# A change to a kernel

A Trainium2 kernel in raw Bass. Each change is traced through the code before it is run; then its result is given, and at the end why.

## The inputs

The reference program's inputs, by name, type and shape:

~~~text
x: float32 [4, 256, 256]
ctx_512: float32 [4, 256, 64]
mask_SxS2_bk1: bool [256, 256]
mask_BxS2_bf0: bool [4, 256]
L0_attn_wq: float32 [256, 2048]
L0_attn_wk: float32 [256, 512]
L0_attn_wv: float32 [256, 512]
L0_attn_wo: float32 [2048, 256]
L0_xattn_Wq: float32 [64, 64]
L0_xattn_bq: float32 [64]
L0_xattn_Wk: float32 [64, 64]
L0_xattn_bk: float32 [64]
L0_ffn_weight: float32 [256, 256]
L0_ffn_scale: float32 [256]
L0_ffn_expert_masks: float32 [32, 256, 256]
L0_ffn_router_w: float32 [32, 256]
~~~

## The kernel

This version passes the check below. Parts that the changes do not touch are left out, as marked.

~~~python
import concourse.bass as bass
from concourse import mybir
from contextlib import ExitStack
B, S, H = 4, 256, 256
NH, NG, D = 16, 4, 128
HG = NH // NG
CHUNK, NCH, TOPK = 32, 8, 4
E_N = 32
CTX = 64
P = 128
KC = H // P
TT = S // P
NT = B * TT
STEPS = NG * 2
NA = NT - TT
EXTRA = NA - 1
SEGS = EXTRA + E_N
ROW = 264
# ... lines 19 to 24 left out
USES = {0: ["K", "Q", "V0", "V1"], 1: ["Q"], 2: ["K", "Q"], 3: ["Q"],
        4: ["K", "Q"], 5: ["Q"], 6: ["K", "Q"], 7: ["Q"]}
USE0 = {l: sum(len(USES[m]) for m in range(l)) for l in range(9)}
ROPE0 = {l: sum(u in ("K", "Q") for m in range(l) for u in USES[m]) for l in range(9)}
N_USE, N_ROPE, PRE = USE0[8], ROPE0[8], 3
SLICES = ["K", "Q0", "V", "Q1", "O0", "Q2", "Q3", "O1", "O2", "O3"]
LATE_HI = {0: 6, 1: 7, 2: 8, 3: 9}
# ... lines 32 to 43 stand in the diff
    ALU, ACT, AX = mybir.AluOpType, mybir.ActivationFunctionType, mybir.AxisListType
    with ExitStack() as ctx:
        def sb(name, shape, dt=fp32):
            return ctx.enter_context(nc.sbuf_tensor(name, shape, dt))
        def pb(name, shape, dt=fp32):
            return ctx.enter_context(nc.psum_tensor(name, shape, dt))
        def sem(name):
            return ctx.enter_context(nc.semaphore(name))
        experts = sb("experts", [P, E_N, KC, H], fp16)
        exp_flat = experts[:, :, :, :].rearrange("p e k o -> p (e k o)")
        spill = sb("spill", [P, 2048])
        early = sb("early", [P, 3072])
# ... lines 56 to 61 left out
        rows = sb("rows", [P, NT, ROW])
        xscore = sb("xscore", [P, NT, ROW])
        xnrow = sb("xnrow", [P, TT, H])
        xnT_hi = sb("xnT_hi", [P, KC, S], f32r)
        xnT_lo = sb("xnT_lo", [P, KC, S], f32r)
        qs = sb("qs", [P, 2, 2, 2, S])
        qt, swap = qs[:, 0], qs[:, 1]
        kt = sb("kt", [P, 2, S + NCH])
        values = sb("values", [P, TT, NG * D])
        pp = sb("pp", [P, 4, 384])
# ... lines 72 to 74 left out
        tab_sb = sb("tab_sb", [P, 4, S])
        cos_sb, sin_sb, cosq_sb, sinq_sb = (tab_sb[:, i] for i in range(4))
        con_all = sb("con_all", [P, 256 + P])
        con, id_sb = con_all[:, 0:256], con_all[:, 256:256 + P]
        id_bf = sb("id_bf", [P, P], bf16)
        ct_bf = sb("ct_bf", [P, 3, P], bf16)
        cau_bf, tri_bf = ct_bf[:, 0], ct_bf[:, 1:3]
# ... lines 82 to 88 stand in the diff
        last_yT = sb("last_yT", [P, 2, TT, P])
        last_y = sb("last_y", [P, TT, H])
        last_oh = sb("last_oh", [P, TT * E_N], bf16)
        smask_sb = sb("smask_sb", [P, TT, S], u8)
        kmask_sb = sb("kmask_sb", [P, B, S], u8)
# ... lines 94 to 98 left out
        iota_s = ffn_sb[:, KC * (H + E_N):KC * (H + E_N) + S]
        tern = ffn_sb[:, 0:KC * H].rearrange("p (k o) -> p k o", k=KC)
        rw_sb = ffn_sb[:, KC * H:KC * (H + E_N)].rearrange("p (k e) -> p k e", k=KC)
        tern_flat = tern[:, :, :].rearrange("p k o -> p (k o)")
        tern_h = sb("tern_h", [P, KC * H], fp16)
        fs_sb = sb("fs_sb", [P, H])
# ... lines 105 to 111 stand in the diff
        idxx = sb("idxx", [P, TT, 8], u32)
        xqk = setup_in[:, 1024:3072].rearrange("p (a n) -> p a n", a=2)
        oh = xnrow[:, 0, 0:NA * E_N // 2].bitcast(bf16)
# ... lines 115 to 127 stand in the diff
        bound = con[:, 144:151]
        eps2, neg_half2 = con[:, 176:178], con[:, 178:180]
        token = con[:, 160:168]
# ... lines 131 to 145 left out
        exp_q = small[:, 240:240 + NA]
        edge_e = small[:, 248:248 + EXTRA]
        place = small[:, 256:256 + NA]
        tile_f = small[:, 264:264 + E_N]
        rw_sum = small[:, 304:336]
# ... lines 151 to 153 left out
        banks = pb("banks", [P, 8, 512])
        proj = banks[:, 0:2]
        sc = banks[:, 2:6]
        ot = banks[:, 6]
# ... lines 158 to 165 stand in the diff
        normed_rows_ready, xnT_in_bank, xnT_hi_ready, xnT_lo_ready = sem("normed_rows_ready"), sem("xnT_in_bank"), sem("xnT_hi_ready"), sem("xnT_lo_ready")
        proj_filled, proj_read_by_act, proj_read_by_dve = sem("proj_filled"), sem("proj_read_by_act"), sem("proj_read_by_dve")
        sin_part_ready, rotation_done, chunk_sums_ready = sem("sin_part_ready"), sem("rotation_done"), sem("chunk_sums_ready")
        recips_ready = sem("recips_ready")
        scores_ready, row_min_ready, exp_ready, probs_ready = sem("scores_ready"), sem("row_min_ready"), sem("exp_ready"), sem("probs_ready")
        probsT_in_bank, probsT_ready = sem("probsT_in_bank"), sem("probsT_ready")
        product_in_bank, oT_hi_ready, oT_lo_ready, output_added = sem("product_in_bank"), sem("oT_hi_ready"), sem("oT_lo_ready"), sem("output_added")
        dve_softmax, dve_ternary, dve_norm, dve_post = sem("dve_softmax"), sem("dve_ternary"), sem("dve_norm"), sem("dve_post")
        x1_ready, x1_normed, x2_ready, cross_scored = sem("x1_ready"), sem("x1_normed"), sem("x2_ready"), sem("cross_scored")
        cross_max_ready, cross_exp_ready, x2_normed, x2T_in_bank = sem("cross_max_ready"), sem("cross_exp_ready"), sem("x2_normed"), sem("x2T_in_bank")
        x2T_ready = sem("x2T_ready")
        top_found, top_indexed = sem("top_found"), sem("top_indexed")
        logits_in_bank, logits_read, expert_ready, logit_exp_ready = sem("logits_in_bank"), sem("logits_read"), sem("expert_ready"), sem("logit_exp_ready")
        row_facts_ready, unit_ready = sem("row_facts_ready"), sem("unit_ready")
        x_rest_loaded, consts_loaded, tables_loaded, ffn_loaded = sem("x_rest_loaded"), sem("consts_loaded"), sem("tables_loaded"), sem("ffn_loaded")
        causal_loaded = sem("causal_loaded")
        mask_bias_ready, pace = sem("mask_bias_ready"), sem("pace")
        var_eps_ready, var_eps2_ready = sem("var_eps_ready"), sem("var_eps2_ready")
        stats_ready, rstd_ready, stats2_ready, rstd2_ready = sem("stats_ready"), sem("rstd_ready"), sem("stats2_ready"), sem("rstd2_ready")
        key_masks_loaded, experts_ready = sem("key_masks_loaded"), sem("experts_ready")
# ... lines 186 to 193 stand in the diff
        def use(b, l, name):
            return PRE + N_USE * b + USE0[l] + USES[l].index(name)
        def bank(l, name):
            return (PRE + USE0[l] + USES[l].index(name)) % 2
        def rope(b, l, name):
            return PRE + N_ROPE * b + ROPE0[l] + (0 if name == "K" or l % 2 else 1)
# ... lines 200 to 202 left out
        def batches(eng, body):
# ... lines 204 to 206 left out
            body(B - 1, False, True)
        def w(name, part):
            t = w_hi if part == 0 else w_lo
            return t[:, SLICES.index(name), :]
        PARTS = ((0, 0), (0, 1), (1, 0))
        def load_seg(engine, table, a, b, top):
# ... lines 213 to 220 stand in the diff
            copy(dst, src).then_inc(done, 1)
        block = ctx.enter_context(nc.Block())
        def read_back(eng, m):
            eng.dma_start(xscore[:, 2 * m:2 * m + 2, :], scratch[2 * m * P:2 * (m + 1) * P].rearrange("(i p) n -> p i n", p=P)).then_inc(back[m], 16)
        @block.sync
        def _(sp):
# ... lines 227 to 232 left out
            sp.dma_start(rows[:, 0:TT, 0:H], xr[:, 0:TT]).then_inc(x0_loaded, 16)
            load_w(0)
            load_w(1)
            sp.dma_start(tab_sb[:, :, :].rearrange("p a s -> p (a s)"), tables).then_inc(tables_loaded, 16)
            for i in range(2, len(SLICES)):
                load_w(i)
                if i == 3:
                    sp.dma_start(rows[:, TT:NT, 0:H], xr[:, TT:NT]).then_inc(x_rest_loaded, 16)
            sp.wait_ge(tl["scattered"], 16 * NA)
            for m in range(NA // 2):
                read_back(sp, m)
            sp.wait_ge(lb["scattered"], 16 * TT)
            sp.dma_start(xscore[:, NA:NT, :], scratch[NA * P:NT * P].rearrange("(i p) n -> p i n", p=P)).then_inc(lb["back"], 16)
            sp.wait_ge(lb["back"], 16)
        @block.gpsimd
        def _(pool):
            def inverse_std(mv_, rstd_, s_in, n, s_out, s_add):
                pool.wait_ge(s_in, n)
                nc.gpsimd.tensor_tensor(rstd_, mv_[:, :, 1], eps2, ALU.add).then_inc(s_add, 1)
# ... lines 252 to 273 left out
            def load_masks(i):
                pool.wait_ge(w_lo_ready, i + 1)
                pool.dma_start(experts[:, 4 * i:4 * i + 4].rearrange("p e k o -> p (e k o)"),
                               masks[:, 4 * i * KC * H:4 * (i + 1) * KC * H]).then_inc(masks_loaded, 16)
            load_masks(0)
            load_masks(1)
            def body(b, first, last):
                for l in range(STEPS):
# ... lines 282 to 301 left out
                    if last and l == 2:
                        inverse_std(mv2, rstd2, stats2_ready, 2 * (b - 1) + 2, rstd2_ready, var_eps2_ready)
                    if l == 0:
                        pool.wait_ge(masks_loaded, 32 * (b + 1))
                    if first and l == 0:
                        pool.wait_ge(dve_ternary, 4)
                    for m in ((), (4, 5))[l == 5] if last and l in (4, 5) else (l,):
                        e_ap = experts[:, bass.ds(b * STEPS + m, 1), :, :].rearrange("p a k o -> p (a k o)")
                        nc.gpsimd.tensor_tensor(e_ap, e_ap, tern_h[:, :], ALU.mult).then_inc(experts_ready, 1)
                    if l == 3 and not last:
                        inverse_std(mv, rstd, stats_ready, b + 2, rstd_ready, var_eps_ready)
                    if not first and l in ((1,) if last else (1, 4)):
# ... lines 314 to 316 left out
            def scatters(i0, i1):
                pool.wait_ge(tl["places"], 1)
                for i in range(i0, i1):
                    nc.gpsimd.indirect_dma_start(scratch, bass.IndirectOffsetOnAxis(slot_u[:, i:i + 1], 0),
# ... lines 321 to 326 stand in the diff
                n_.then_inc(tl["normed"], 1)
            def cross_scores(p):
                pool.wait_ge(x1_normed, p + 1)
                if isinstance(p, int) and p == 0:
                    pool.wait_ge(setup_by_act, 8)
                nc.gpsimd.tensor_tensor(post[:, :, :], post[:, :, :], xscore[:, bass.ds(TT * p, TT), 0:S], ALU.mult).then_inc(cross_scored, 1)
                pool.wait_ge(cross_scored, 2 * p + 1)
                pool.wait_ge(mask_bias_ready, 2 * p + 2)
                nc.gpsimd.tensor_tensor(post[:, :, :], post[:, :, :], bias_x[:, :, :], ALU.add).then_inc(cross_scored, 1)
# ... lines 336 to 341 left out
            for i in range(NA, NT):
                nc.gpsimd.indirect_dma_start(scratch, bass.IndirectOffsetOnAxis(slot_u[:, i:i + 1], 0),
                                             rows[:, i, :], None).then_inc(lb["scattered"], 16)
            pool.wait_ge(tl["tokens"], 1)
            for i in range(NT):
                pool.wait_ge(tl["finished"], i + 1)
                nc.gpsimd.indirect_dma_start(out, bass.IndirectOffsetOnAxis(tok_u[:, i:i + 1], 0),
                                             xscore[:, i, 0:H], None).then_inc(tl["written"], 16)
            pool.wait_ge(tl["written"], 16 * NT)
        @block.scalar
        def _(act):
# ... lines 353 to 355 left out
            def split_hi(i):
                act.wait_ge(weight_loaded[i], 16)
                nc.scalar.activation(w_hi[:, i, :], raw[SLICES[i]], ACT.Copy).then_inc(w_hi_ready, 1)
            def copy_ot(dst, s_):
                nc.scalar.activation(dst, ot[:, :], ACT.Copy).then_inc(s_, 1)
            def halves(i, r, n_, bk, width):
                act.wait_ge(proj_filled, n_ + 1)
                need(act, rotation_done, r - 1)
                src = proj[:, bk, 0:width * S].rearrange("p (h s) -> p h s", h=width)
# ... lines 365 to 387 left out
            def body(b, first, last):
                for l in range(STEPS):
# ... lines 390 to 402 left out
                    if not (first and l == 0):
# ... lines 404 to 406 left out
                        nc.scalar.activation(pT[:, :, :], sc[:, 2 * qq:2 * qq + 2, 0:384], ACT.Copy).then_inc(probsT_ready, 1)
# ... lines 408 to 433 left out
                    if l == 0:
                        for i, name in enumerate(("V0", "V1")):
                            act.wait_ge(proj_filled, use(b, 0, name) + 1)
                            nc.scalar.activation(values[:, i, :], proj[:, bank(0, name), :], ACT.Copy).then_inc(proj_read_by_act, 1)
                    if last and l == AT_LOGITS:
# ... lines 439 to 448 stand in the diff
                    late = isinstance(p, int) and p >= B - 2
                    for t in range(TT):
                        i = nc.scalar.activation(post[:, t, :], post[:, t, :], ACT.Exp, bias=xnm[:, t:t + 1],
                                                 scale=rstd2[:, t:t + 1] if late else 1.0, accum_out=xsum[:, t:t + 1])
                    i.then_inc(cross_exp_ready, 1)
                if l == 6:
                    act.wait_ge(x2T_in_bank, p + 1)
                    nc.scalar.activation(post[:, :, :].rearrange("p k s -> p (k s)"), x2T[:, :], ACT.Copy).then_inc(x2T_ready, 1)
                if l == 7:
                    act.wait_ge(expert_ready, p + 1)
                    for t in range(TT):
                        i = nc.scalar.activation(logit[:, t, :], logit[:, t, :], ACT.Exp, bias=lnm[:, t:t + 1],
                                                 scale=rstd2[:, t:t + 1] if isinstance(p, int) and p == LAST else 1.0, accum_out=lsum[:, t:t + 1])
# ... lines 462 to 469 stand in the diff
            sorted_hi(0)
            act.wait_ge(probsT_in_bank, V)
            act.wait_ge(product_in_bank, V - 1)
            nc.scalar.activation(pT[:, :, :], sc[:, 2:4, 0:384], ACT.Copy).then_inc(probsT_ready, 1)
# ... lines 474 to 480 left out
            act.wait_ge(x2_normed, B)
            nc.scalar.activation(last_rows[:, :, 0, :], last_y[:, :, :], ACT.Copy, scale=XN_UNIT).then_inc(lb["rows_hi"], 1)
            post_act(LAST, 7)
            act.wait_ge(lb["x_in_bank"], 1)
            act.wait_ge(lb["cleared"], 1)
            copy_last_x(lambda to, src: nc.scalar.activation(to, src, ACT.Copy), 0, lb["x_copied"])
        @block.vector
        def _(dve):
            def tt(out_, a, b_, op):
                return nc.vector.tensor_tensor(out_, a, b_, op)
            def carrier():
                dve.sem_inc(pace, 1)
            class Chain:
                def __init__(self, s, per):
                    self.s, self.per, self.base, self.n = s, per, 0, 0
                def at(self, base):
# ... lines 497 to 581 left out
            def softmax_max(v, l):
# ... lines 583 to 585 left out
                dve.wait_ge(scores_ready, v + 1)
# ... lines 587 to 592 left out
                mark = s2[:, :, MARK0:MARK0 + 16]
# ... lines 594 to 598 left out
                for h in range(2):
                    view = s2[:, h, P:384].rearrange("p (n c) -> p n c", c=CHUNK)
                    nc.vector.tensor_tensor_reduce(out=view, in0=view, in1=selb[:, h].unsqueeze(2).to_broadcast([P, NCH, CHUNK]),
                                                       scale=1.0, scalar=3.0e38, op0=ALU.add, op1=ALU.min, accum_out=nm[q][:, 2 + h:3 + h]).then_inc(row_min_ready, 1)
# ... lines 603 to 605 left out
            def ot_lo(v1):
                dve.wait_ge(oT_hi_ready, v1 + 1)
                tt(oT_lo[:, :, :].rearrange("p k s -> p (k s)"), ot[:, :], oT_hi[:, :, :].rearrange("p k s -> p (k s)").bitcast(fp32),
                   ALU.subtract).then_inc(oT_lo_ready, 1)
            def body(b, first, last):
                for l in range(STEPS):
                    v = b * STEPS + l
# ... lines 613 to 629 stand in the diff
                                if name == "K":
                                    g = (l // 2 + 1) % NG
                                    times_cos(use(b, l, name), bank(l, name), 1, kt[:, g % 2:g % 2 + 1, 0:S])
# ... lines 633 to 664 left out
                    if last and l == AT_LOGITS:
                        take_logits(b - 1, proj[:, bank(4, "K"), :])
                        post_dve(b - 1, 7)
                        one_hot()
                    if last and l == AT_TABLES:
                        sort_tables()
# ... lines 671 to 678 stand in the diff
                dve.wait_ge(logit_exp_ready, p + 1)
                nc.vector.tensor_scalar(lsum, lsum, XN_UNIT, None, ALU.mult).then_inc(unit_ready, 1)
                dve.wait_ge(unit_ready, p + 1)
                nc.vector.reciprocal(rows[:, bass.ds(TT * p, TT), 257:258].rearrange("p t a -> p (t a)"), lsum).then_inc(row_facts_ready, 1)
            def centre_logits():
                dve.wait_ge(logits_in_bank, B)
                dve.wait_ge(stats2_ready, 2 * B)
                dve.wait_ge(lb["rw_sum"], 1)
# ... lines 687 to 695 left out
            def post_dve(p, l):
                base = p * POST_N
                r2 = rows[:, bass.ds(TT * p, TT), 0:H]
                if l == 1:
                    dve.wait_ge(output_added, STEPS * (p + 1))
                    tt(r2, r2, y[:, :, :], ALU.add).then_inc(x1_ready, 1)
# ... lines 702 to 704 left out
                if l == 0:
                    if isinstance(p, int) and p == 0 or not isinstance(p, int):
                        dve.wait_ge(key_masks_loaded, 32)
                    tt(bias_x[:, :, :], smask_sb[:, :, :], kmask_sb[:, bass.ds(p, 1), :].to_broadcast([P, TT, S]), ALU.max).then_inc(mask_bias_ready, 1)
# ... lines 709 to 752 left out
                if l == 7:
# ... lines 754 to 766 left out
                    nc.vector.tensor_scalar(rows[:, bass.ds(TT * p, TT), 256:257].rearrange("p t a -> p (t a)"), idxx[:, :, 0],
                                            float(E_N - 1), None, ALU.min).then_inc(expert_ready, 1)
# ... lines 769 to 776 left out
            ends = run3[:, :, NA - 1]
            def one_hot():
# ... lines 779 to 781 left out
                dve.wait_ge(expert_ready, B - 1)
                tt(oh3, rows[:, 0:NA, 256].unsqueeze(2).to_broadcast([P, NA, E_N]), iota_e.unsqueeze(1).to_broadcast([P, NA, E_N]),
                   ALU.is_equal).then_inc(tl["onehot"], 1)
            def sort_places():
                top_weight(B - 2)
                tc.wait()
                dve.wait_ge(tl["counts"], 1)
                n = NA * E_N
                tc(nc.vector.tensor_tensor_scan(run[:, 0:n], ot[:, 0:n], zero_row, 0.0, ALU.add, ALU.add))
                i = tt(place_w[:, 0:n], ot[:, n:2 * n], run[:, 0:n], ALU.add)
                tc.count(i)
                dve.wait_ge(tl["chain"], tc.n)
                dve.sem_inc(tl["ranked"], 1)
# ... lines 795 to 805 stand in the diff
                tc.count(nc.vector.scalar_tensor_tensor(edge_c, ends.unsqueeze(1).to_broadcast([P, EXTRA, E_N]), 0.0,
                                                        bound[:, 0:EXTRA].unsqueeze(2).to_broadcast([P, EXTRA, E_N]), ALU.add, ALU.is_lt))
                tc(nc.vector.scalar_tensor_tensor(tile_c, bound[:, 0:EXTRA].unsqueeze(1).to_broadcast([P, E_N - 1, EXTRA]), 0.0,
# ... lines 809 to 875 stand in the diff
            tt(last_oh.rearrange("p (e i) -> p i e", i=TT), rows[:, NA:NT, 256].unsqueeze(2).to_broadcast([P, TT, E_N]),
               iota_e.unsqueeze(1).to_broadcast([P, TT, E_N]), ALU.is_equal).then_inc(lb["onehot"], 1)
            dve.wait_ge(lb["rows_hi"], 1)
            nc.vector.scalar_tensor_tensor(last_rows[:, :, 1, :], last_y[:, :, :], XN_UNIT, last_rows[:, :, 0, :],
                                           ALU.mult, ALU.subtract).then_inc(lb["rows_lo"], 1)
            dve.wait_ge(lb["counts"], 1)
            lc(nc.vector.tensor_tensor_scan(last_run, ot[:, 0:TT * E_N], zero_row[:, 0:TT * E_N], 0.0, ALU.add, ALU.add))
            dve.wait_ge(lb["counts"], 2)
# ... lines 884 to 886 left out
            for t in range(TT):
                nc.vector.tensor_scalar(perm[:, t, :], iota_s, last_place[:, t:t + 1], None, ALU.is_equal).then_inc(lb["perm"], 1)
# ... lines 889 to 891 left out
            lc.count(nc.vector.tensor_reduce(last_edge, last_low, AX.X, ALU.add))
            lc(nc.vector.scalar_tensor_tensor(last_i[:, 1:E_N], last_ends[:, 0:E_N - 1], 2.0, last_start[:, 1:E_N], ALU.mult, ALU.add))
            nc.vector.tensor_copy(last_i[:, E_N:E_N + 1], last_edge).then_inc(lb["tables"], 1)
            top_weight(LAST)
            dve.wait_ge(row_facts_ready, B)
            nc.vector.tensor_scalar(slot_u[:, NA:NT], last_place, float(NA * P), None, ALU.add).then_inc(lb["slots"], 1)
# ... lines 898 to 917 stand in the diff
            spare = [sc[:, 2, :], sc[:, 3, :], y[:, :, :].rearrange("p t n -> p (t n)"), ot[:, :]]
            def transposes(src, bank_):
                for t in range(TT):
                    for kc in range(KC):
                        i = nc.tensor.transpose(bank_[:, kc * S + t * P:kc * S + (t + 1) * P], src[:, t, kc * P:(kc + 1) * P], id_sb[:, :])
# ... lines 923 to 930 left out
            transposes(xnrow, ot).then_inc(xnT_in_bank, 1)
# ... lines 932 to 1018 left out
            def body(b, first, last):
                for l in range(STEPS):
# ... lines 1021 to 1056 left out
                    if l == 5 and not last:
                        pe.wait_ge(normed_rows_ready, b + 2)
                        pe.wait_ge(proj_read_by_act, use(b, 6, "K") - 1)
                        pe.wait_ge(proj_read_by_dve, dve_seen(use(b, 6, "K"), b, 6, "K"))
                        transposes(xnrow, proj[:, bank(6, "K"), :]).then_inc(xnT_in_bank, 1)
# ... lines 1062 to 1069 left out
                    if last and l == AT_LOGITS:
                        pe.wait_ge(x2_normed, b)
                        pe.wait_ge(proj_read_by_act, use(b, 4, "K") - 1)
                        pe.wait_ge(proj_read_by_dve, dve_seen(use(b, 4, "K"), b, 4, "K"))
                        transposes(post, proj[:, bank(4, "K"), :]).then_inc(x2T_in_bank, 1)
                    if not (first and l == 0):
                        if not first and not last and l == 7:
                            pe.wait_ge(logits_read, b + 1)
                        if last and l == AT_COUNTS:
                            pe.wait_ge(tl["ranked"], 1)
                        if l == 1:
                            pe.wait_ge(proj_read_by_act, use(b, 0, "V1") + 1)
                        weigh(v - 1, ((l - 1) % STEPS) // 2)
                    if last and l == AT_LOGITS:
                        pe.wait_ge(x2T_ready, b)
                        token_logits(proj[:, bank(4, "K"), :])
# ... lines 1086 to 1095 stand in the diff
                    if first and l == 7:
                        pe.wait_ge(w_lo_ready, len(SLICES))
                    if l == 0:
# ... lines 1099 to 1118 left out
            def sort_counts(v):
                n = NA * E_N
                pe.wait_ge(tl["onehot"], 1)
                pe.wait_ge(oT_hi_ready, v)
                pe.wait_ge(oT_lo_ready, v)
                mm(ot[:, 0:n], tri_bf[:, 1], oh, start=True, stop=True)
                mm(ot[:, n:2 * n], tri_bf[:, 0], oh, start=True, stop=True).then_inc(tl["counts"], 1)
            def router_sums():
                pe.wait_ge(lb["ones"], 1)
                pe.wait_ge(proj_read_by_act, PRE + N_USE * LAST + USE0[5])
                pe.wait_ge(proj_read_by_dve, PRE + N_ROPE * LAST + ROPE0[5])
# ... lines 1130 to 1232 stand in the diff
    import numpy as np
    import concourse.bacc as bacc
    from concourse.bass_utils import run_bass_kernel_spmd
# ... lines 1236 to 1280 left out
~~~

## The check

Each version is built for the chip and then run in the instruction-level simulator with its race detector on. The run must end, and the outputs must be finite and agree with the reference within bounds. A version can fail by a data race, a semaphore race, a deadlock, NaN or inf, wrong values, a read of memory that it has not written, or a refusal by the build. The simulator fills memory that was never written with NaN and refuses most reads of bytes that still belong to an earlier tile.

## Change 1, to the kernel above

~~~diff
--- before.py
+++ after.py
@@ -32,12 +32,11 @@
 LATE_LO = {0: 5, 1: 6, 2: 7, 3: 8, 4: 9}
 XN_UNIT = 2048.0
 LAST = B - 1
-RING = 22
+WIDE = 4 * P * NA
 LAST_POST = {0: 0, 1: 1, 2: 4, 3: 7}
 AT_LOGITS, AT_COUNTS, AT_TABLES, AT_COLUMNS = 3, 4, 5, 6
-HALVES = (4, 6)
-STAGED_AT = {"product": 2, "x1": 5, "exp": 9, "std": 13, "logits": 17, "perm": 17}
-MULTIPLIED_AT = {"product": 2, "rows": 9, "logits": 10, "counts": 14, "perm": 16, "starts": 17}
+HALVES = (6, 3)
+TIMES_AT = {"product": 2, "rows": SEGS, "logits": SEGS, "counts": SEGS + 6, "perm": SEGS + 10}
 def program(nc, x, ctxT, smask, kmask, wq, wk, wv, wo, xw, ffw, ffscale, masks, tables, consts, causal, out, scratch):
     fp32, f32r, bf16, fp16 = mybir.dt.float32, mybir.dt.float32r, mybir.dt.bfloat16, mybir.dt.float16
     u32, i32, u8 = mybir.dt.uint32, mybir.dt.int32, mybir.dt.uint8
@@ -82,7 +81,6 @@
         post = sb("post", [P, TT, H])
         bias_x = sb("bias_x", [P, TT, H], bf16)
         zeros_bf = sb("zeros_bf", [P, 512], bf16)
-        expT = sb("expT", [P, NA * P], fp16)
         last_rows = sb("last_rows", [P, TT, 2, H], fp16)
         perm = sb("perm", [P, TT, S], fp16)
         last_x = sb("last_x", [P, KC, 4 * S], fp16)
@@ -105,7 +103,7 @@
         ctx_sb = setup_in[:, 0:1024]
         slot_u = sb("slot_u", [P, NT], u32)
         tok_u = sb("tok_u", [P, NT], u32)
-        seg_i = sb("seg_i", [P, 3, E_N], i32)
+        seg_i = sb("seg_i", [P, 2, E_N], i32)
         last_i = sb("last_i", [P, E_N + 1], i32)
         ct_f = probs[:, 0, :]
         lg8x = sb("lg8x", [P, TT, 8])
@@ -115,13 +113,13 @@
         zero_row = zeros_bf[:, :].bitcast(fp32)[:, 0:NA * E_N]
         work = spill
         run, place_w, expert_w, tile_w = (work[:, i * 256:(i + 1) * 256] for i in range(4))
-        sortedT = qs[:, :, :, :, :].rearrange("p a b c s -> p (a b c s)").bitcast(fp16)[:, 0:4 * NA * P].rearrange("p (x k n) -> p x k n", x=2, k=KC)
-        stage_in = [spill[:, 0:6 * H], tab_sb[:, :, :].rearrange("p a s -> p (a s)"), values[:, :, :].rearrange("p a n -> p (a n)"),
-                    pp[:, :, :].rearrange("p a n -> p (a n)"), kt[:, 0, 0:S], kt[:, 1, 0:S]]
-        stage_x = [part[:, i:i + H].bitcast(fp16).rearrange("p (x k n) -> p x k n", x=2, k=KC) for part in stage_in for i in range(0, part.shape[1], H)]
-        stage_m = early[:, :].bitcast(fp16)[:, 0:SEGS * P].rearrange("p (j n) -> p j n", j=SEGS)
-        weighted = early[:, 0:NT * H].rearrange("p (i n) -> p i n", i=NT)
-        row_pairs = (xnrow, spill[:, NA * H:(NA + 2) * H].rearrange("p (i n) -> p i n", i=2), early[:, 2560:3072].rearrange("p (i n) -> p i n", i=2))
+        scratch_f = qs[:, :, :, :, :].rearrange("p a b c s -> p (a b c s)")
+        sortedT = early[:, :].bitcast(fp16).rearrange("p (k n) -> p k n", k=KC)
+        sorted_tiles = early[:, :].bitcast(fp16).rearrange("p (k t n x) -> p k t n x", k=KC, t=NA, x=2)
+        sorted_yT = [part.rearrange("p (i n) -> p i n", i=NA) for part in (tab_sb[:, :, :].rearrange("p a s -> p (a s)")[:, 0:NA * P],
+                                                                          values[:, :, :].rearrange("p a n -> p (a n)")[:, 0:NA * P])]
+        weighted = spill[:, 0:NT * H].rearrange("p (i n) -> p i n", i=NT)
+        row_pairs = (xnrow, spill[:, NA * H:(NA + 2) * H].rearrange("p (i n) -> p i n", i=2), scratch_f[:, 0:512].rearrange("p (i n) -> p i n", i=2))
         cand = con[:, 0:7]
         ncand = con[:, 8:15]
         iota_e = con[:, 72:104]
@@ -158,8 +156,10 @@
         y_flat = banks[:, 7]
         y = y_flat.rearrange("p (t n) -> p t n", t=TT)
         sums_flat = banks[:, :, :].rearrange("p b n -> p (b n)")[:, 0:NA * H]
+        wide_flat = banks[:, 0:NA, :].rearrange("p b n -> p (b n)")
         sort_bank = (0, 1, 3)
-        last_bank = (3, 4)
+        last_bank = (6, 7)
+        out_bank = (5, 6)
         x0_loaded, cross_loaded, masks_loaded = sem("x0_loaded"), sem("cross_loaded"), sem("masks_loaded")
         weight_loaded = [sem(f"weight_loaded{i}") for i in range(len(SLICES))]
         w_hi_ready, w_lo_ready = sem("w_hi_ready"), sem("w_lo_ready")
@@ -186,8 +186,8 @@
         setup_by_pe, setup_by_act, setup_by_dve = sem("setup_by_pe"), sem("setup_by_act"), sem("setup_by_dve")
         idle_zeroed = sem("idle_zeroed")
         idle_bf = post[:, :, :].rearrange("p t n -> p (t n)").bitcast(bf16)[:, 0:512]
-        tl = {n: sem("tl_" + n) for n in ("onehot", "counts", "chain", "places", "scattered", "tokens", "row_experts", "ranked", "normed", "transposed",
-                                          "sortedT", "expert_columns", "expT", "zeros", "tables", "segment", "masked", "staged", "sortedT_hi", "scaled", "finished", "written")}
+        tl = {n: sem("tl_" + n) for n in ("onehot", "counts", "chain", "places", "scattered", "tokens", "ranked", "normed", "transposed",
+                                          "sortedT", "zeros", "tables", "half_done", "half_read", "y_in_bank", "sortedT_hi", "scaled", "finished", "written")}
         lb = {n: sem("last_" + n) for n in ("rows_hi", "rows_lo", "onehot", "counts", "chain", "places", "perm", "tables", "x_in_bank", "x_copied", "x_added",
                                             "slots", "scattered", "ones", "rw_in_bank", "rw_sum", "centred", "back", "half_done", "yT", "y_in_bank", "cleared")}
         back = [sem(f"tl_back{m}") for m in range(NA // 2)]
@@ -213,8 +213,6 @@
             return nc.values_load_multi_w_load_instructions(
                 seg_i[0:1, table, a:b], engines=[engine], min_val=0, max_val=top,
                 skip_runtime_bounds_check_because="a tile is a count of at most NA - 1 bounds, and an expert ends ahead of a bound below the rows' number")[1]
-        def staged(j):
-            return stage_x[j % RING]
         def copy_last_x(copy, kc, done):
             src = banks[:, last_bank[kc], :].rearrange("p (x t n) -> p t n x", x=2, t=TT)
             dst = last_x[:, kc, :].rearrange("p (t n x) -> p t n x", t=TT, x=2)[:, :, 0:P, :]
@@ -321,6 +319,8 @@
                                                  rows[:, i, :], None).then_inc(tl["scattered"], 16)
             def normalise_pair(m):
                 pool.wait_ge(back[m], 16)
+                if m == 2:
+                    pool.wait_ge(scores_ready, B * STEPS)
                 for i in (2 * m, 2 * m + 1):
                     n_ = nc.gpsimd.tensor_scalar(row_pairs[m][:, i % 2, :], xscore[:, i, 0:H], xscore[:, i, 260:261],
                                                  xscore[:, i, 259:260], ALU.mult, ALU.add)
@@ -439,10 +439,6 @@
                         post_act(b - 1, 7)
                     if not first and not last and l != 6:
                         post_act(b - 1, l)
-                    if last and l == AT_COLUMNS:
-                        act.wait_ge(tl["expert_columns"], 1)
-                        nc.scalar.activation(expT[:, 0:4 * P], proj[:, 0], ACT.Copy)
-                        nc.scalar.activation(expT[:, 4 * P:NA * P], proj[:, 1, 0:(NA - 4) * P], ACT.Copy).then_inc(tl["expT"], 1)
             def post_act(p, l, x2T=ot):
                 if l == 3:
                     act.wait_ge(cross_max_ready, p + 1)
@@ -462,8 +458,8 @@
                     i.then_inc(logit_exp_ready, 1)
             def sorted_hi(m):
                 act.wait_ge(tl["transposed"], m + 1)
-                nc.scalar.activation(sortedT[:, 0, :, 2 * m * P:2 * (m + 1) * P],
-                                     banks[:, sort_bank[m], :].rearrange("p (k s) -> p k s", k=KC), ACT.Copy,
+                nc.scalar.activation(sorted_tiles[:, :, 2 * m:2 * m + 2, 0:P, 0],
+                                     banks[:, sort_bank[m], :].rearrange("p (k t n) -> p k t n", k=KC, t=2), ACT.Copy,
                                      scale=XN_UNIT).then_inc(tl["sortedT_hi"], 1)
             batches(act, body)
             V = B * STEPS
@@ -613,17 +609,11 @@
                     softmax_max(v, l)
                     if last and l == AT_COUNTS:
                         sort_places()
-                    if last and l == AT_TABLES:
-                        sort_row_experts()
                     if last and l == AT_LOGITS:
                         post_dve(b - 1, 5)
                     if last and l == AT_COLUMNS:
                         dve.wait_ge(lb["rw_in_bank"], 1)
                         nc.vector.tensor_copy(rw_sum, proj[:, 0, 0:E_N]).then_inc(lb["rw_sum"], 1)
-                        dve.wait_ge(tl["tables"], 1)
-                        sorted_at.extend(load_seg(mybir.EngineType.DVE, 1, 0, E_N // 2, (NA - 1) * P))
-                    if last and l == 7:
-                        sorted_at.extend(load_seg(mybir.EngineType.DVE, 1, E_N // 2, E_N, (NA - 1) * P))
                     def cosines():
                         if not (last and l >= 6):
                             for name in USES[l]:
@@ -671,8 +661,6 @@
                         post_dve(LAST, 0)
                     if last and l == AT_COUNTS:
                         nc.vector.memset(ones_f, -1.0).then_inc(lb["ones"], 1)
-                    if last and l == 7:
-                        sorted_masks()
             POST_N = 7
             pc = Chain(dve_post, POST_N)
             def top_weight(p):
@@ -795,11 +783,6 @@
                 tc(tt(place_w[:, 0:n], place_w[:, 0:n], oh, ALU.mult))
                 tc(nc.vector.tensor_reduce(place, place_w[:, 0:n].rearrange("p (e i) -> p i e", i=NA), AX.X, ALU.add))
                 nc.vector.tensor_copy(slot_u[:, 0:NA], place).then_inc(tl["places"], 1)
-            def sort_row_experts():
-                rows_c = expert_w[:, 0:NA * E_N].rearrange("p (i e) -> p i e", i=NA)
-                tc(nc.vector.scalar_tensor_tensor(rows_c, ends.unsqueeze(1).to_broadcast([P, NA, E_N]), 0.0, token[:, 0:NA].unsqueeze(2).to_broadcast([P, NA, E_N]),
-                                                  ALU.add, ALU.is_le))
-                nc.vector.tensor_reduce(exp_q, rows_c, AX.X, ALU.add).then_inc(tl["row_experts"], 1)
             def sort_tables():
                 edge_c = place_w[:, 0:EXTRA * E_N].rearrange("p (i e) -> p i e", i=EXTRA)
                 tile_c = tile_w[:, 0:EXTRA * (E_N - 1)].rearrange("p (e i) -> p e i", i=EXTRA)
@@ -809,67 +792,43 @@
                                                   ends[:, 0:E_N - 1].unsqueeze(2).to_broadcast([P, E_N - 1, EXTRA]), ALU.add, ALU.is_le))
                 tc.count(nc.vector.tensor_reduce(edge_e, edge_c, AX.X, ALU.add))
                 tc(nc.vector.tensor_reduce(tile_f[:, 1:E_N], tile_c, AX.X, ALU.add))
-                nc.vector.tensor_scalar(seg_i[:, 0, :], tile_f, float(H), None, ALU.mult)
-                nc.vector.tensor_scalar(seg_i[:, 1, :], tile_f, float(P), None, ALU.mult)
-                nc.vector.tensor_copy(seg_i[:, 2, 0:EXTRA], edge_e).then_inc(tl["tables"], 1)
-            sorted_at = []
-            def sorted_masks():
-                dve.wait_ge(tl["expT"], 1)
-                for j in range(SEGS):
-                    e = j - EXTRA
-                    src = expT[:, (j + 1) * P:(j + 2) * P] if e < 0 else expT[:, bass.ds(sorted_at[e], P)]
-                    which = edge_e[:, j:j + 1] if e < 0 else float(e)
-                    nc.vector.tensor_scalar(stage_m[:, j], src, which, None, ALU.is_equal).then_inc(tl["masked"], 1)
+                tc(nc.vector.scalar_tensor_tensor(tile_f[:, 1:E_N], tile_f[:, 1:E_N], float(P), ends[:, 0:E_N - 1], ALU.mult, ALU.add))
+                nc.vector.tensor_scalar(seg_i[:, 0, :], tile_f, 2.0, None, ALU.mult)
+                nc.vector.tensor_copy(seg_i[:, 1, 0:EXTRA], edge_e).then_inc(tl["tables"], 1)
             def sorted_lo(m):
                 dve.wait_ge(tl["sortedT_hi"], m + 1)
-                nc.vector.scalar_tensor_tensor(sortedT[:, 1, :, 2 * m * P:2 * (m + 1) * P],
-                                               banks[:, sort_bank[m], :].rearrange("p (k s) -> p k s", k=KC), XN_UNIT,
-                                               sortedT[:, 0, :, 2 * m * P:2 * (m + 1) * P],
+                nc.vector.scalar_tensor_tensor(sorted_tiles[:, :, 2 * m:2 * m + 2, 0:P, 1],
+                                               banks[:, sort_bank[m], :].rearrange("p (k t n) -> p k t n", k=KC, t=2), XN_UNIT,
+                                               sorted_tiles[:, :, 2 * m:2 * m + 2, 0:P, 0],
                                                ALU.mult, ALU.subtract).then_inc(tl["sortedT"], 1)
             batches(dve, body)
             V = B * STEPS
-            def stage(j):
-                if j == 0:
-                    dve.wait_ge(tl["masked"], SEGS)
-                if j <= EXTRA:
-                    dve.wait_ge(tl["sortedT"], (j + 1) // 2 + 1 if j < EXTRA else NA // 2)
-                if j >= RING:
-                    dve.wait_ge(tl["segment"], j - RING + 1)
-                e = j - EXTRA
-                src = sortedT[:, :, :, (j + 1) * P:(j + 2) * P] if e < 0 else sortedT[:, :, :, bass.ds(sorted_at[e], P)]
-                tt(staged(j).rearrange("p x k n -> p (x k) n"), src.rearrange("p x k n -> p (x k) n"),
-                   stage_m[:, j].unsqueeze(1).to_broadcast([P, 2 * KC, P]), ALU.mult).then_inc(tl["staged"], 1)
+            def sorted_sums(o):
+                dve.wait_ge(tl["half_done"], o + 1)
+                for i in range(NA):
+                    r = nc.vector.tensor_reduce(sorted_yT[o][:, i, :], banks[:, i, :].rearrange("p (n x) -> p n x", x=2)[:, 0:P, :], AX.X, ALU.add)
+                r.then_inc(tl["half_read"], 1)
+            def last_sum(o, t):
+                half = banks[:, HALVES[o] + t, :].rearrange("p (n x) -> p n x", x=2)
+                nc.vector.tensor_reduce(last_yT[:, o, t, :], half[:, 0:P, :], AX.X, ALU.add).then_inc(lb["yT"], 1)
             def finish(i, total):
-                if i == 0:
-                    dve.wait_ge(tl["segment"], SEGS)
                 nc.vector.scalar_tensor_tensor(weighted[:, i, :], total, xscore[:, i, 257:258],
                                                fs_sb[:, :], ALU.mult, ALU.mult).then_inc(tl["scaled"], 1)
                 dve.wait_ge(tl["scaled"], i + 1)
                 tt(xscore[:, i, 0:H], weighted[:, i, :], xscore[:, i, 0:H], ALU.add).then_inc(tl["finished"], 1)
             lc = Chain(lb["chain"], 0)
-            last_run, last_rank, last_low = early[:, 2384:2448], early[:, 2448:2512], early[:, 2512:2544]
+            last_run, last_rank, last_low = scratch_f[:, 512:576], scratch_f[:, 576:640], scratch_f[:, 640:672]
             last_ends = last_run.rearrange("p (e i) -> p e i", e=E_N)[:, :, TT - 1]
-            done = [0]
-            def stages(upto):
-                while done[0] < upto:
-                    stage(done[0])
-                    done[0] += 1
-            sorted_lo(0)
-            stages(1)
-            sorted_lo(1)
-            stages(STAGED_AT["product"])
+            for m in range(NA // 2):
+                sorted_lo(m)
             ot_lo(V - 1)
-            sorted_lo(2)
-            stages(STAGED_AT["x1"])
             post_dve(LAST, 1)
             post_dve(LAST, 2)
             post_dve(LAST, 3)
-            stages(STAGED_AT["exp"])
             post_dve(LAST, 4)
             second_stats(LAST)
-            stages(STAGED_AT["std"])
+            sorted_sums(0)
             post_dve(LAST, 5)
-            stages(STAGED_AT["logits"])
             centre_logits()
             post_dve(LAST, 7)
             dve.wait_ge(expert_ready, B)
@@ -898,20 +857,21 @@
             dve.wait_ge(lb["x_in_bank"], 2)
             dve.wait_ge(lb["cleared"], 1)
             copy_last_x(nc.vector.tensor_copy, 1, lb["x_added"])
-            stages(SEGS)
+            sorted_sums(1)
             dve.wait_ge(lb["back"], 16)
             nc.vector.tensor_copy(tok_u[:, :], xscore[:, :, 258]).then_inc(tl["tokens"], 1)
+            dve.wait_ge(lb["half_done"], 1)
+            for t in range(TT):
+                last_sum(0, t)
             for i in range(NA):
+                dve.wait_ge(tl["y_in_bank"], i // 2 + 1)
                 finish(i, sums_flat[:, i * H:(i + 1) * H])
             dve.wait_ge(lb["half_done"], 2)
-            for s_ in range(TT):
-                for o in range(2):
-                    half = banks[:, HALVES[o] + s_, :].rearrange("p (n x) -> p n x", x=2)
-                    i = nc.vector.tensor_reduce(last_yT[:, o, s_, :], half[:, 0:P, :], AX.X, ALU.add)
-                i.then_inc(lb["yT"], 1)
+            for t in range(TT):
+                last_sum(1, t)
             for t in range(TT):
                 dve.wait_ge(lb["y_in_bank"], t + 1)
-                finish(NA + t, banks[:, last_bank[t], 0:H])
+                finish(NA + t, banks[:, out_bank[t], 0:H])
         @block.tensor
         def _(pe):
             mm = nc.tensor.matmul
@@ -1086,10 +1046,9 @@
                     if last and l == AT_TABLES:
                         router_sums()
                     if last and l == AT_COLUMNS:
-                        sort_columns()
                         pe.wait_ge(tl["tables"], 1)
-                        out_at.extend(load_seg(mybir.EngineType.PE, 0, 0, E_N, (NA - 1) * H))
-                        extra_e.extend(load_seg(mybir.EngineType.PE, 2, 0, EXTRA, E_N - 1))
+                        sorted_at.extend(load_seg(mybir.EngineType.PE, 0, 0, E_N, WIDE - 2 * P))
+                        edge_at.extend(load_seg(mybir.EngineType.PE, 1, 0, EXTRA, E_N - 1))
                     if last and l == 7:
                         for m in range(NA // 2):
                             transpose_sorted(m)
@@ -1130,103 +1089,103 @@
                 for kc in range(KC):
                     i = mm(proj[:, 0, 0:E_N], ones_f, rw_sb[:, kc, :], start=(kc == 0), stop=(kc == KC - 1))
                 i.then_inc(lb["rw_in_bank"], 1)
-            def sort_columns():
-                pe.wait_ge(tl["row_experts"], 1)
-                pe.wait_ge(lb["rw_sum"], 1)
-                pe.wait_ge(proj_read_by_act, PRE + N_USE * LAST + USE0[6])
-                pe.wait_ge(proj_read_by_dve, PRE + N_ROPE * LAST + ROPE0[6])
-                for i in range(NA):
-                    e_ = mm(proj[:, i // 4, (i % 4) * P:(i % 4 + 1) * P], exp_q[:, i:i + 1].to_broadcast([P, P]), id_sb[:, :], start=True, stop=True)
-                e_.then_inc(tl["expert_columns"], 1)
             def transpose_sorted(m):
                 pe.wait_ge(tl["normed"], m + 1)
                 if m == 0:
-                    pe.wait_ge(tl["expT"], 1)
+                    pe.wait_ge(lb["rw_sum"], 1)
+                    pe.wait_ge(proj_read_by_act, PRE + N_USE * LAST + USE0[6])
+                    pe.wait_ge(proj_read_by_dve, PRE + N_ROPE * LAST + ROPE0[6])
                 for i in (2 * m, 2 * m + 1):
                     for kc in range(KC):
                         t_ = nc.tensor.transpose(banks[:, sort_bank[m], (kc * 2 + i % 2) * P:(kc * 2 + i % 2 + 1) * P],
                                                  row_pairs[m][:, i % 2, kc * P:(kc + 1) * P], id_sb[:, :])
                 t_.then_inc(tl["transposed"], 1)
-            out_at, extra_e = [], []
+            sorted_at, edge_at = [], []
             batches(pe, body)
             V = B * STEPS
             transpose_probs(V - 1, 1)
             output(V - 2, 6)
             weigh(V - 1, NG - 1)
-            pe.wait_ge(tl["zeros"], 1)
-            pe.wait_ge(tl["sortedT"], 2)
-            for m in range(3):
-                mm(banks[:, m, :], id_bf[:, :], zeros_bf[:, :], start=True, stop=False, skip_group_check=True)
+            pe.wait_ge(tl["sortedT"], NA // 2)
             pe.wait_ge(experts_ready, E_N)
-            def multiply(j):
-                pe.wait_ge(tl["staged"], j + 1)
-                e = j - EXTRA
-                for part in range(2):
-                    for kc in range(KC):
-                        i = mm(sums_flat[:, (j + 1) * H:(j + 2) * H] if e < 0 else sums_flat[:, bass.ds(out_at[e], H)], staged(j)[:, part, kc, :],
-                               experts[:, bass.ds(extra_e[j], 1), kc, :].rearrange("p a n -> p (a n)") if e < 0 else experts[:, e, kc, :],
-                               start=False, stop=False, skip_group_check=True)
-                i.then_inc(tl["segment"], 1)
+            def window(flat, at):
+                return flat[:, at:at + 2 * P] if isinstance(at, int) else flat[:, bass.ds(at, 2 * P)]
+            def part_of(expert, kc, o):
+                if isinstance(expert, int):
+                    return experts[:, expert, kc, o * P:(o + 1) * P]
+                return experts[:, bass.ds(expert, 1), kc, o * P:(o + 1) * P].rearrange("p a n -> p (a n)")
+            def times(to, x_of, expert, at, o):
+                for kc in range(KC):
+                    i = mm(window(to, at), part_of(expert, kc, o), window(x_of[:, kc, :], at), start=(kc == 0), stop=(kc == KC - 1), skip_group_check=True)
+                return i
+            def sorted_times(n):
+                o, j = divmod(n, SEGS)
+                if n == SEGS:
+                    pe.wait_ge(tl["half_read"], 1)
+                if j < EXTRA:
+                    i = times(wide_flat, sortedT, edge_at[j], 4 * P * (j + 1), o)
+                else:
+                    i = times(wide_flat, sortedT, j - EXTRA, sorted_at[j - EXTRA], o)
+                if j == SEGS - 1:
+                    i.then_inc(tl["half_done"], 1)
             done = [0]
-            def multiplies(upto):
-                while done[0] < min(upto, SEGS):
-                    multiply(done[0])
+            def until(n):
+                while done[0] < n:
+                    sorted_times(done[0])
                     done[0] += 1
-            multiplies(MULTIPLIED_AT["product"])
+            until(TIMES_AT["product"])
             output(V - 1, 7)
-            multiplies(MULTIPLIED_AT["rows"])
+            until(TIMES_AT["rows"])
             pe.wait_ge(x2_ready, B)
             pe.wait_ge(oT_hi_ready, V)
             pe.wait_ge(oT_lo_ready, V)
             transposes(rows[:, NA:NT, :], ot).then_inc(x2T_in_bank, 1)
-            multiplies(MULTIPLIED_AT["logits"])
+            until(TIMES_AT["logits"])
             pe.wait_ge(x2T_ready, B)
             pe.wait_ge(x1_ready, B)
             token_logits(y_flat)
-            multiplies(MULTIPLIED_AT["counts"])
+            until(TIMES_AT["counts"])
             pe.wait_ge(lb["onehot"], 1)
             pe.wait_ge(logits_read, B + 1)
             mm(ot[:, 0:TT * E_N], tri_bf[:, 1], last_oh[:, :], start=True, stop=True).then_inc(lb["counts"], 1)
             mm(y_flat[:, 0:TT * E_N], tri_bf[:, 0], last_oh[:, :], start=True, stop=True).then_inc(lb["counts"], 1)
-            multiplies(MULTIPLIED_AT["perm"])
+            until(TIMES_AT["perm"])
             pe.wait_ge(lb["perm"], TT)
             pe.wait_ge(lb["rows_lo"], 1)
-            pe.wait_ge(tl["sortedT"], NA // 2)
             for kc in range(KC):
                 for part in range(2):
                     for t in range(TT):
                         i = mm(banks[:, last_bank[kc], part * S:(part + 1) * S], last_rows[:, t, part, kc * P:(kc + 1) * P], perm[:, t, :],
                                start=(t == 0), stop=(t == TT - 1))
                 i.then_inc(lb["x_in_bank"], 1)
-            pe.wait_ge(lb["tables"], 1)
+            until(2 * SEGS)
             def load_last(a, b, top):
                 return nc.values_load_multi_w_load_instructions(
                     last_i[0:1, a:b], engines=[mybir.EngineType.PE], min_val=0, max_val=top,
                     skip_runtime_bounds_check_because="a start is below the rows' number, and an expert ends ahead of a bound below it")[1]
+            pe.wait_ge(lb["tables"], 1)
             edge = load_last(E_N, E_N + 1, E_N - 1)[0]
-            starts = load_last(0, 16, 6 * P)
-            multiplies(MULTIPLIED_AT["starts"])
             pe.wait_ge(lb["x_copied"], 1)
             pe.wait_ge(lb["x_added"], 1)
-            def last_segment(at, weights, mark):
+            for o in range(2):
+                last_flat = banks[:, HALVES[o]:HALVES[o] + TT, :].rearrange("p b n -> p (b n)")
+                if o == 1:
+                    pe.wait_ge(tl["half_read"], 2)
+                    for i in range(NA):
+                        for a in range(2):
+                            t_ = nc.tensor.transpose(banks[:, i // 2, (i % 2) * H + a * P:(i % 2) * H + (a + 1) * P], sorted_yT[a][:, i, :], id_sb[:, :])
+                        if i % 2 == 1:
+                            t_.then_inc(tl["y_in_bank"], 1)
+                times(last_flat, last_x, edge, 4 * P, o)
+                for e in range(E_N):
+                    if e % 16 == 0:
+                        starts = load_last(e, e + 16, 6 * P)
+                    i = times(last_flat, last_x, e, starts[e % 16], o)
+                i.then_inc(lb["half_done"], 1)
+            for t in range(TT):
+                pe.wait_ge(lb["yT"], TT + t + 1)
                 for o in range(2):
-                    to = banks[:, HALVES[o]:HALVES[o] + 2, :].rearrange("p b n -> p (b n)")
-                    for kc in range(KC):
-                        i = mm(window(to, at), weights(kc, o), window(last_x[:, kc, :], at), start=(kc == 0), stop=(kc == KC - 1), skip_group_check=True)
-                    if mark:
-                        i.then_inc(lb["half_done"], 1)
-            def window(flat, at):
-                return flat[:, at:at + 2 * P] if isinstance(at, int) else flat[:, bass.ds(at, 2 * P)]
-            last_segment(4 * P, lambda kc, o: experts[:, bass.ds(edge, 1), kc, o * P:(o + 1) * P].rearrange("p a n -> p (a n)"), False)
-            for e in range(E_N):
-                if e == 16:
-                    starts = load_last(e, e + 16, 6 * P)
-                last_segment(starts[e % 16], lambda kc, o: experts[:, e, kc, o * P:(o + 1) * P], e == E_N - 1)
-                multiplies(done[0] + (2 if e < 12 else 1))
-            for s_ in range(TT):
-                pe.wait_ge(lb["yT"], s_ + 1)
-                for o in range(2):
-                    i = nc.tensor.transpose(banks[:, last_bank[s_], o * P:(o + 1) * P], last_yT[:, o, s_, :], id_sb[:, :])
+                    i = nc.tensor.transpose(banks[:, out_bank[t], o * P:(o + 1) * P], last_yT[:, o, t, :], id_sb[:, :])
                 i.then_inc(lb["y_in_bank"], 1)
 def kernel(x, ctx_512, mask_SxS2_bk1, mask_BxS2_bf0, L0_attn_wq, L0_attn_wk, L0_attn_wv, L0_attn_wo, L0_xattn_Wq,
            L0_xattn_bq, L0_xattn_Wk, L0_xattn_bk, L0_ffn_weight, L0_ffn_scale, L0_ffn_expert_masks, L0_ffn_router_w):
~~~

### Trace

1. The hunks in order.
   - Constants: `WIDE` = 4·128·6 = 3072, `HALVES` = (6,3), `TIMES_AT`; RING and staging go.
   - Buffers: `expT` goes and `seg_i` shrinks. `sortedT` moves from `qs` to `early` as `sorted_tiles`. `sorted_yT` overlays `tab_sb` and `values`, `weighted` overlays `spill`, and row pair 2 and the last-sort scratch go into `qs`.
   - Banks: `wide_flat` is banks 0-5, `last_bank` (6,7), `out_bank` (5,6).
   - Semaphores: tl gains half_done, half_read and y_in_bank, and loses the staging names.
   - Pool: a wait on `scores_ready` before pair 2.
   - ACT: the `expT` copies go and `sorted_hi` has a new layout.
   - DVE: row experts, masks and stages go; `sorted_sums` and `last_sum` come.
   - PE: `sort_columns` and `multiply` go; `times`, `sorted_times` and two passes over `last_x` come.

2. Addresses. `tile_f*P + ends`, doubled, gives 2·ends + 256·tile. For tile 1 and end 130 that is 516, which is bank 1 (512) plus 2·2. The largest case, ends = 768 and tile = 5, gives 2816 = `WIDE - 2*P`. An in-tile row is at most 127, so a window ends at column 254+256 = 510, inside 2 KiB. An end of 768 uses columns 256-511 of bank 5. No matmul crosses a bank, as the Trainium skill's PSUM page demands.

3. Coverage of what is read. Edge segments j=0..4 write at 512..2560, which is columns 0-255 of banks 1-5. Expert 0 writes tile 0 from column 0, given `tile_f[0]`=0 (its initialisation is left out). Later experts overwrite from their starts. `sorted_sums` reads `[:, 0:P, :]`, 256 columns, all written. In each window kc=0 has start=True and kc=1 accumulates, with no other group open in that bank in between. This closes.

4. Table chain. `tc(... tile_f ...)` is followed by the unwrapped `tensor_scalar(seg_i...)`, the same form as the earlier reduce then tensor_scalar. The body of `Chain` is left out. PE waits on tl tables before loading; DVE produces them at l=5 and PE loads at l=6.

5. Pool wait. Could `pool.wait_ge(scores_ready, B * STEPS)` =32 block PE? PE's `transpose_sorted(2)` at l=7 needs normed 3. DVE's `softmax_max(v,l)` heads its body and waits for v+1. Where PE issues scores(31) against the l=7 transposes is left out, so that order is not proved here. The reads of `qs` end with those scores, so the overwrite of `qs[0:512]` is ordered by this wait.

6. Tail, first half. PE waits for sortedT 3, so banks 0, 1 and 3 have been read by ACT and DVE. Banks 4-5 were copied to pT before `weigh(V-1)`. Banks 2-3 were consumed by the step before. `until(2)`, output to bank 7, `until(37)` increments half_done to 1. DVE runs ot_lo, post steps 1-4 and second_stats, then `sorted_sums(0)` waits for 1. Nothing PE needs for n=0..36 waits on that reduction. DVE increments half_read and PE's n=37 needs 1. No cycle.

7. Does moving `sorted_lo(2)` ahead of `ot_lo(V-1)` deadlock? ACT's lines between are left out. Even if `sorted_hi(2)` follows the oT_hi copy, that copy needs `product_in_bank` V from `weigh(V-1)`, which PE issues before it waits on sortedT. It closes.

8. Banks 6-7. The `last_bank` matmuls wait for lb perm 2, produced after DVE scanned the counts in ot and y. ACT reads bank 6 at x_in_bank 1, DVE reads bank 7 at 2. The o=0 pass into 6-7 waits for x_copied and x_added. While it runs, `sorted_sums(1)` reads only 0-5.

9. Second half. After n=73 half_done is 2; the reduction makes half_read 2. PE then transposes y into banks 0-2 (i=0: bank 0; i=3: bank 1, column 256; i=5: bank 2) and writes o=1 into 3-4. DVE finishes from 0-2 behind y_in_bank 1..3. lb yT goes 1,2 from o=0, then 3,4. PE waits for 3 and 4 and writes bank 5, then bank 6, whose reader `last_sum(0,0)` is counted. Banks are disjoint throughout.

10. SBUF overlays. `tab_sb` is written after half_done 1, past all rope work. `values` is written after half_done 2, past the last weigh. `weighted` covers `spill[1536:2048]`, read by PE's pair 1 transposes, which precede sortedT. `last_run` is in `qs[512:672]`, past its last scores. All closed.

11. Operands. `sorted_tiles[:, :, 2m:2m+2, 0:P, 0]` has three free dimensions, 2×2×128, written by ACT and read by a DVE two-input op. One input is PSUM and one is SBUF, so no second PSUM input. The fp16 output is in SBUF. Legal on the printed rules. SBUF use falls.

12. Contents of the windows. The view `(k t n x)` over 6144 fp16 gives n = 6144/(2·6·2) = 256 per tile. `sorted_hi` and `sorted_lo` write n in 0:P only. Columns 256-511 of each tile are never written under this name. An expert starting at in-tile row 60 reads columns 120..375, hence 256..375 of the gap. Who wrote those bytes? No memset of `early` is printed, and the diff adds none. `lb["cleared"]` guards `last_x`, whose tiles have the same gap, but no matching wait guards `sortedT`.

13. What is there instead? `ctx_sb` (1024) plus `xqk` (2048) is 3072 words, which equals `early`. That fits the fp32 values of `setup_in`, though lines 56-61 are left out. Read as fp16, the low half of an fp32 word is essentially arbitrary bits; an all-ones five-bit exponent occurs about once in 32. With 12 gaps of 256 halves on 128 partitions, inf and NaN patterns are practically certain unless something cleared them.

14. Do they reach the result? Moving columns are independent, so the bad values land in PSUM columns 256-510 of banks 0-5. `sorted_sums` skips them and the y transposes overwrite banks 0-2 completely. The output stays finite, but matmul results on the way hold NaN or inf. The earlier path multiplied compact tiles and never fed such gaps to PE.

15. Weighing. Banks, semaphores and addresses hold. The unproved order of step 5 is minor. The outstanding defect is the uncleared gap in `sorted_tiles`, read by the first expert window whose start is past row 0 of its tile. It is harmless to final values but non-finite in intermediate PSUM, and the check counts NaN or inf as a failure. The forecast is a non-finite intermediate, with real doubt because the gap's results are discarded and its history lies in unprinted lines.

Verdict before the run: it produces NaN or inf (chance of passing: 50 in 100).

### Result

The version was refused by the build.

~~~text
AssertionError: scalar_tensor_tensor: in1 lowers to [[6144, 128], [3072, 2], [512, 2], [2, 128]], which has 3 free dimensions of more than one element; the compiler back end takes at most two besides the partition dimension (contiguous dimensions merge: slice or rearrange the operand so that they do, or issue one scalar_tensor_tensor per outer index) (the compiler back end: "ScalarTensorTensor instruction requires 2D or 3D inputs")
  line 1237, in kernel: program(nc, *args, out, scratch)
  line 483, in program: @block.vector
  line 823, in _: sorted_lo(m)
  line 800, in sorted_lo: nc.vector.scalar_tensor_tensor(sorted_tiles[:, :, 2 * m:2 * m + 2, 0:P, 1],
~~~

## Trying a fix

The message names `in1` of the `scalar_tensor_tensor` in `sorted_lo`: behind the partition pair [6144, 128] stand [3072, 2], [512, 2] and [2, 128]. These are `kc`, the tile and the row. A tile holds 2·256 = 512 halves but the view takes 0:P at step 2, 256 halves' worth, so tile and row cannot merge; `kc` steps 6·512 = 3072 against two tiles' 1024, so it cannot merge either. Three dimensions remain where two are allowed. The change's new interleaved `sorted_tiles` layout in `sorted_lo` set this off, and the output has the same shape. The repair needs one instruction per `kc`, with the same bytes written and one increment of `tl["sortedT"]` per pair. Changing the layout instead would break the windows. The other printed `scalar_tensor_tensor` operands show no third dimension; `sorted_hi` is an activation, which this message does not name.

~~~diff
--- before.py
+++ after.py
@@ -798,8 +798,10 @@
             def sorted_lo(m):
                 dve.wait_ge(tl["sortedT_hi"], m + 1)
-                nc.vector.scalar_tensor_tensor(sorted_tiles[:, :, 2 * m:2 * m + 2, 0:P, 1],
-                                               banks[:, sort_bank[m], :].rearrange("p (k t n) -> p k t n", k=KC, t=2), XN_UNIT,
-                                               sorted_tiles[:, :, 2 * m:2 * m + 2, 0:P, 0],
-                                               ALU.mult, ALU.subtract).then_inc(tl["sortedT"], 1)
+                for kc in range(KC):
+                    i = nc.vector.scalar_tensor_tensor(sorted_tiles[:, kc, 2 * m:2 * m + 2, 0:P, 1],
+                                                       banks[:, sort_bank[m], kc * S:(kc + 1) * S].rearrange("p (t n) -> p t n", t=2), XN_UNIT,
+                                                       sorted_tiles[:, kc, 2 * m:2 * m + 2, 0:P, 0],
+                                                       ALU.mult, ALU.subtract)
+                i.then_inc(tl["sortedT"], 1)
             batches(dve, body)
             V = B * STEPS
~~~

Each instruction now has the free pairs [512, 2] and [2, 128] on its fp16 operands, and a contiguous 256-column bank half. The two write disjoint halves, and the increment sits on the second, as in `sorted_sums`, so PE's count of 3 stands. No space is added. The refusal had stopped the build before the PE block, so faults there remain possible, as do the unwritten gaps of step 12; their results are discarded, which leaves a pass somewhat likelier than not. Chance of passing: 62 in 100.

The patched version read memory that it had not written, or went out of bounds.

~~~text
RuntimeError: Attempt to read data for sbuf tensor early (id: 8) accessed memory that's partially uninitialized
~~~

### A second try, on top of the first

The first fault is gone: the build went through. The second, which the refusal hid, now shows: the run read bytes of `early` that nothing had written. The message names no line, so tying it to the windows is inference. `sorted_hi` and `sorted_lo` write n in 0:P of each tile's 256 rows, halves 0 to 255 of 512, while `window` takes 256 halves from any even offset, as step 12 recounts. Expert windows at 2·end + 256·tile with an in-tile row past 0 reach the gap. Whatever `early` held before evidently does not cover it. The repair must write all 12 gaps ahead of PE's windows, for instance ahead of the third increment of `tl["sortedT"]`, which PE awaits. Clearing them in the last `sorted_lo`, after three counts of `tl["sortedT_hi"]`, leaves no ACT write to `sorted_tiles` in flight.

~~~diff
--- before.py
+++ after.py
@@ -798,4 +798,6 @@
             def sorted_lo(m):
                 dve.wait_ge(tl["sortedT_hi"], m + 1)
+                if m == NA // 2 - 1:
+                    nc.vector.memset(early[:, :].rearrange("p (a n) -> p a n", a=KC * NA)[:, :, P:2 * P], 0.0)
                 for kc in range(KC):
                     i = nc.vector.scalar_tensor_tensor(sorted_tiles[:, kc, 2 * m:2 * m + 2, 0:P, 1],
~~~

As fp32, a tile is 256 words and its gap words 128 to 255, so one memset with two free dimensions fills the 12 gaps and touches no sorted row. It precedes the third increment on the same engine. Earlier users of `early` are likely finished, since the unchanged kernel had DVE and Pool write it about then. No space or semaphore is added. Later stages of the tail have still not been run, which is the main doubt. Chance of passing: 72 in 100.

The patched version passed the check.

The run confirms both cures together for the check; the patched version was not run on a chip. The first hunk is needed for the build. The memset only satisfies the check: the gap columns land in PSUM columns that `sorted_sums` skips, so the outputs are the same with or without it. The second try's judgement that the earlier users of `early` have finished rests partly on left-out lines. The first hunk alone did not pass, and the second was not run alone.

## Why change 1 failed

The deciding rule, at most two free dimensions besides the partition for `scalar_tensor_tensor`, comes from the message. The passing kernel's packed `sortedT[:, 0, :, 2 * m * P:2 * (m + 1) * P]` was k by 256, two dimensions, which kept these lines within it.

The second fault falls under another rule of the check: every byte that a matmul reads has to have been written, even where its product is discarded. Before the change, `stage` read only packed 128-column tiles of `sortedT`, all of them written by ACT and DVE, and `stage_m`, written in full by `sorted_masks`. `sortedT` had no padding to be read.

On a chip. The build refuses this version, so no program exists and nothing reaches a chip.

The trace in hindsight. Step 11 went wrong. It counted the operand right, "three free dimensions, 2×2×128", then closed with "Legal on the printed rules". That treated the absence of a printed limit as permission and gave one verdict for two different instructions, the ACT copy and `scalar_tensor_tensor`. The new layout's extra tile axis was the thing to test on each instruction that touches it.

Step 12 correctly found the gaps, and the run after the first try bears it out. Step 13 took the gaps to hold old data throughout; the message says that part of what was read had never been written. So the right forecast for the gaps was a read of unwritten memory, not the non-finite intermediate of step 15. That question comes before whether bad values reach the result, and a build refusal comes before both. Step 14 put the affected PSUM columns at 256-510; a window starting at 2816 reaches column 511 of bank 5.

To carry over. When a change pads or interleaves a buffer, write the step and count of every operand after merging, and compare the free dimensions left with the limit of that particular instruction: `scalar_tensor_tensor` takes at most two besides the partition. Then find the instruction that writes the padding before any window reads it.
